# A change to a kernel

A Trainium2 kernel in Tile for eight cores. Each change is traced through the code before it is run; then its result is given, and at the end why.

## The inputs

From the reference program:

~~~python
kernel_name = 'mk_decoder_postln_d1_seqx_r8_ccca5e'
~~~

The reference program's inputs, by name, type and shape, before any split over the cores:

~~~text
x: bfloat16 [8, 128, 256]
fside_S2_0: bfloat16 [128]
ctx_2048: bfloat16 [8, 128, 256]
L0_attn_Wq: bfloat16 [256, 256]
L0_attn_bq: bfloat16 [256]
L0_attn_Bq: bfloat16 [16, 256]
L0_attn_Aq: bfloat16 [256, 16]
L0_attn_Wk: bfloat16 [256, 256]
L0_attn_bk: bfloat16 [256]
L0_attn_Bk: bfloat16 [16, 256]
L0_attn_Ak: bfloat16 [256, 16]
L0_attn_Wv: bfloat16 [256, 256]
L0_attn_bv: bfloat16 [256]
L0_attn_Bv: bfloat16 [16, 256]
L0_attn_Av: bfloat16 [256, 16]
L0_attn_Wo: bfloat16 [256, 256]
L0_attn_bo: bfloat16 [256]
L0_attn_Bo: bfloat16 [16, 256]
L0_attn_Ao: bfloat16 [256, 16]
L0_xattn_k: bfloat16 [16, 256]
L0_ffn_wg: bfloat16 [256, 8]
L0_ffn_w1: bfloat16 [8, 128, 256]
L0_ffn_w2: bfloat16 [8, 256, 128]
~~~

## The kernel

This version passes the check below.

~~~python
import concourse.bass as bass
import concourse.tile as tile
from concourse import mybir
from concourse.replica_groups import get_cc_xor_peer_info
F32 = mybir.dt.float32
BF = mybir.dt.bfloat16
ALU = mybir.AluOpType
ACTF = mybir.ActivationFunctionType
AX = mybir.AxisListType
ENG = mybir.EngineType
BIG = 1e30
EPS = 1e-5
def input_shard_spec():
    full = ("core_a", "core_b", "hbm")
    return {"x": (full, None, None), "ctx_2048": (full, None, None)}
def bcast(ap, axis, n):
    a = ap.unsqueeze(axis)
    shape = list(a.shape)
    shape[axis] = n
    return a.to_broadcast(shape)
def kernel(tc: tile.TileContext, ins: dict, outs: list) -> None:
    nc = tc.nc
    out = outs[0]
    pe, dve, act, pool, sp = nc.tensor, nc.vector, nc.scalar, nc.gpsimd, nc.sync
    with (
        tc.tile_pool(name="const", bufs=1) as cst,
        tc.tile_pool(name="ps", bufs=1, space=bass.MemoryType.PSUM) as psp,
        tc.manual_schedule(engines={ENG.PE, ENG.Activation, ENG.DVE, ENG.Pool, ENG.SP}),
    ):
        cnt = [0]
        def sb(shape, dtype=BF, name="t"):
            cnt[0] += 1
            return cst.tile(shape, dtype, name=f"{name}{cnt[0]}", tag=f"{name}{cnt[0]}")
        def ps(b, shape, dtype=F32):
            cnt[0] += 1
            return psp.tile(shape, dtype, name=f"ps{cnt[0]}", tag=f"bank{b}")
        def flip(t):
            a = t[:]
            return bass.AP(a.tensor, a.offset + 127, [list(a.ap[0]), [128, 2], [-1, 128]])
        def halves(ap):
            return ap.rearrange("p (c l) -> p c l", c=2)
        every = sb([128, 8, 256], BF, "every")
        x_sb = sb([128, 256], BF, "x")
        W = {n: sb([128, 2, 256], BF, "W" + n) for n in "qkvo"}
        Bqk = sb([64, 256], BF, "Bqk")
        At = [sb([128, 2, 64], BF, "A" + n) for n in "qk"]
        AzT = sb([128, 2, 256], BF, "AzT")
        uT = sb([128, 128], BF, "uT")
        Bv = sb([128, 256], BF, "Bv")
        Bo = sb([128, 256], BF, "Bo")
        Av = sb([128, 2, 128], BF, "Av")
        Ao = sb([128, 2, 128], BF, "Ao")
        bvo = sb([128, 2, 2], BF, "bvo")
        ident = sb([128, 128], BF, "ident")
        nident = sb([128, 128], BF, "nident")
        warm = sb([128, 256], BF, "warm")
        dve.memset(warm[:], 0.0)
        for t in range(2):
            dve.memset(At[t][:], 0.0)
        dve.memset(AzT[64:128], 0.0)
        dve.memset(uT[64:128, :], 1.0)
        dve.memset(Av[:], 0.0)
        dve.memset(Bv[:], 0.0)
        wv = lambda n: ins[f"L0_attn_W{n}"].rearrange("(c p) d -> p c d", p=128)
        aw = lambda n: ins[f"L0_attn_A{n}"].rearrange("(c p) r -> p c r", p=128)
        brow = lambda n: ins[f"L0_attn_b{n}"][:].unsqueeze(0)
        bcol = lambda n: ins[f"L0_attn_b{n}"].rearrange("(c p) -> p c", p=128)
        def dup_b(eng, t, n):
            src = ins[f"L0_attn_B{n}"][:, :]
            eng.dma_start(Bqk[32 * t:32 * t + 32, :], bass.AP(src.tensor, src.offset, [[0, 2], [256, 16], [1, 256]]))
        kap = ins["L0_xattn_k"][:, :]
        T = sb([128, 16, 256], BF, "T")
        kd = nc.dram_tensor("kd", [16, 384], BF, kind="Internal")
        ctx = sb([128, 256], BF, "ctx")
        c8 = nc.dram_tensor("c8", [8, 16, 256], BF, kind="Internal")
        w1 = sb([128, 8, 256], BF, "w1")
        x1r = sb([128, 8, 256], BF, "x1r")
        w2 = sb([128, 8, 2, 128], BF, "w2")
        wg = sb([128, 2, 8], BF, "wg")
        skip = sb([128, 1], BF, "skip")
        vones = sb([128, 16, 17], BF, "vones")
        ctxr = sb([128, 256], BF, "ctxr")
        sp.dma_start(x_sb[:], ins["x"].rearrange("b s d -> (b s) d"))
        act.dma_start(W["q"][:], wv("q"))
        dup_b(pool, 1, "k")
        dup_b(pool, 0, "q")
        pool.memset(ident[:], 1.0)
        pool.affine_select(out=ident[:], in_=ident[:], pattern=[[1, 128]], compare_op=ALU.is_equal,
                           fill=0.0, base=0, channel_multiplier=-1)
        sp.dma_start(W["k"][:], wv("k"))
        sp.dma_start(At[1][:, :, 32:48], aw("k"))
        act.dma_start(At[0][:, :, 0:16], aw("q"))
        act.preload_act_table_set("exp_and_friends")
        pool.dma_start(AzT[64:65, 0, :], brow("q"))
        pool.dma_start(AzT[64:65, 1, :], brow("k"))
        sp.dma_start(Av[:, :, 0:16], aw("v"))
        sp.dma_start(W["v"][:], wv("v"))
        pool.dma_start(Bv[0:16, :], ins["L0_attn_Bv"][:, :])
        sp.dma_start(ctx[:], ins["ctx_2048"].rearrange("b s d -> (b s) d"))
        sp.dma_start(W["o"][:], wv("o"))
        w2v = ins["L0_ffn_w2"].rearrange("e (p s) h -> p e s h", s=2)
        def late_loads():
            pool.dma_start(skip[:], ins["fside_S2_0"][:].unsqueeze(1))
            pool.dma_start(Ao[:, :, 32:48], aw("o"))
            pool.dma_start(Bo[32:48, :], ins["L0_attn_Bo"][:, :])
            pool.dma_start(wg[:], ins["L0_ffn_wg"].rearrange("(c p) e -> p c e", p=128))
            pool.memset(vones[:], 1.0)
            sp.dma_start(kd[:, 128:384], kap[:, :])
            sp.dma_start(kd[:, 0:128], warm[0:16, 0:128])
            sp.dma_start(bvo[:, 0, :], bcol("v"))
            sp.dma_start(w1[:], ins["L0_ffn_w1"].rearrange("e h d -> h e d"))
            sp.dma_start(c8[:, :, :], ins["ctx_2048"].rearrange("b (h i) d -> (b i) h d", i=8))
            sp.dma_start(bvo[:, 1, :], bcol("o"))
            kdap = kd[:, :]
            def load_t(h):
                sp.dma_start(T[:, h:h + 8, :],
                             bass.AP(kdap.tensor, kdap.offset + 384 * h + 1, [[1, 128], [384, 8], [1, 256]]))
            load_t(0)
            sp.dma_start(w2[:, 4:8], w2v[:, 4:8])
            load_t(8)
            c8ap = c8[:, :, :]
            def load_x1r(a, n):
                for h2 in range(2):
                    sp.dma_start(x1r[64 * h2:64 * h2 + 64, a:a + n, :].rearrange("p a l -> p (a l)"),
                                 bass.AP(c8ap.tensor, c8ap.offset + 2048 * h2 + 256 * a, [[0, 8], [4096, 8], [1, 256 * n]]))
            load_x1r(0, 2)
            load_x1r(2, 6)
        eo = sb([128, 2], F32, "eo")
        dve.reduce_sum(eo[:], ident[:].rearrange("p (a b d) -> p b a d", b=2, d=16), axis=AX.XY)
        nlo = sb([128, 1], F32, "nlo")
        dve.tensor_scalar(nlo[:], eo[:, 1:2], -1.0, None, ALU.mult)
        m8 = sb([128, 2, 8], F32, "m8")
        dve.memset(m8[:, 1, :], 3.0e38)
        epst = sb([128, 1], F32, "eps")
        dve.memset(epst[:], EPS)
        def warmup(b, n, w=128):
            pw = ps(b, [128, 256])
            for _ in range(n):
                pe.matmul(pw[:, 0:w], warm[:, 0:128], warm[:, 0:w], start=True, stop=True)
        def transposes(b, src, n=2):
            p = ps(b, [128, n, 128], BF)
            for c in range(n):
                pe.transpose(p[:, c, :], src(c), ident[:])
            return p
        warmup(7, 8, 256)
        p = transposes(0, lambda c: x_sb[:, c * 128:(c + 1) * 128])
        xT = sb([128, 2, 128], BF, "xT")
        dve.tensor_copy(xT[:], p[:])
        warmup(7, 3)
        WT = {n: sb([128, 2, 256], BF, "WT" + n) for n in "qkvo"}
        CR = sb([128, 3, 128], BF, "CR")
        ia = ident[:]
        ident_r = bass.AP(ia.tensor, ia.offset + 127, [list(ia.ap[0]), [-1, 128]])
        for j in range(3):
            dve.tensor_scalar(CR[:, j, :], ident_r, float(j == 1), -1.0 / 256, ALU.mult, ALU.add)
        CRr = [CR[:, 1:3, :].rearrange("p a b -> p (a b)"), CR[:, 0:2, :].rearrange("p a b -> p (a b)")]
        CI = sb([128, 128], BF, "CI")
        dve.tensor_scalar(CI[:], ident[:], -1.0 / 256, None, ALU.add)
        dve.memset(Ao[:], 0.0)
        dve.memset(Bo[:], 0.0)
        late_loads()
        def wtrans(b, n):
            p = ps(b, [128, 2, 256], BF)
            for oc in range(2):
                for dc in range(2):
                    pe.transpose(p[:, dc, oc * 128:(oc + 1) * 128], W[n][:, oc, dc * 128:(dc + 1) * 128], ident[:])
                yield p
        def atrans(b, t):
            p = ps(b, [64, 2, 128], BF)
            for c in range(2):
                pe.transpose(p[:, c, :], At[t][:, c, :], ident[:])
            act.mul(AzT[0:64, t, :], p[:].rearrange("p c o -> p (c o)"), 0.5)
        p = list(wtrans(1, "q"))[0]
        act.copy(WT["q"][:], p[:])
        wk_ = wtrans(2, "k")
        pbt = ps(3, [128, 2, 64], BF)
        for c in range(2):
            pe.transpose(pbt[:, c, :], Bqk[:, c * 128:(c + 1) * 128], ident[0:64, 0:64])
        next(wk_)
        pwk = next(wk_)
        BT = sb([128, 2, 64], BF, "BT")
        dve.tensor_copy(BT[:], pbt[:])
        for t in (0, 1):
            dve.tensor_copy(At[t][:, :, 32 * t + 16:32 * t + 32], At[t][:, :, 32 * t:32 * t + 16])
        dve.tensor_scalar(nident[:], ident[:], -1.0, None, ALU.mult)
        dve.tensor_copy(WT["k"][:], pwk[:])
        pu = ps(5, [64, 128])
        for c in range(2):
            pe.matmul(pu[:], BT[:, c, :], xT[:, c, :], start=c == 0, stop=c == 1)
        uhi = sb([64, 128], BF, "uhi")
        dve.tensor_copy(uhi[:], pu[:])
        dve.scalar_tensor_tensor(uT[0:64, :], uhi[:], nlo[0:64, :], pu[:], ALU.mult, ALU.add)
        gsum = sb([128, 16], F32, "gsum")
        dve.reduce_sum(gsum[:], ident[:].rearrange("p (a b) -> p a b", b=8), axis=AX.X)
        m16 = sb([128, 2, 8], F32, "m16")
        dve.reduce_sum(m16[:], ident[:].rearrange("p (a b i) -> p a i b", a=2, i=8), axis=AX.X)
        atrans(4, 0)
        atrans(6, 1)
        qT = sb([128, 2, 128], BF, "qT")
        kEO = sb([128, 2, 2, 128], BF, "kEO")
        pq = ps(0, [128, 2, 128])
        pk = [ps(1, [128, 128]), ps(3, [128, 128])]
        dst = {"q": [pq[:, 0, :], pq[:, 1, :]], "k": [pk[0][:], pk[1][:]]}
        ids = [ident[:], ident[:]]
        def lora_t(b, A, rhs, evac):
            p = ps(b, [128, 256])
            for c in range(2):
                pe.matmul(p[:] if rhs is CRr else p[:, c * 128:(c + 1) * 128], A[:, c, :], rhs[c], start=c == 0, stop=c == 1)
            AT = sb([128, 256], BF, "AT")
            evac(AT[:], p[:])
            return AT
        D = [slice(dc * 128, dc * 128 + 128) for dc in range(2)]
        def merged_w(p, n, dc, rhs, first):
            for oc in range(2):
                pe.matmul(p if rhs is CRr else p[:, oc * 128:(oc + 1) * 128], W[n][:, oc, D[dc]], rhs[oc],
                          start=first and oc == 0, stop=False)
        def merged_b(p, B, dc, AT, last):
            pe.matmul(p, B[:, D[dc]], AT[:], start=False, stop=last)
        def proj(n):
            for oc in range(2):
                O = slice(oc * 128, oc * 128 + 128)
                for dc in range(2):
                    pe.matmul(dst[n][oc], WT[n][:, dc, O], xT[:, dc, :], start=dc == 0 and (oc == 0 or n == "k"), stop=False)
        proj("q")
        proj("k")
        act.copy(flip(ctxr), halves(ctx[:]))
        ATv = lora_t(5, Av, ids, lambda o, p: act.mul(o, p, 0.5))
        for t, n in ((1, "k"), (0, "q")):
            for oc in range(2):
                O = slice(oc * 128, oc * 128 + 128)
                pe.matmul(dst[n][oc], AzT[:, t, O], uT[:], start=False, stop=oc == 1 or n == "k")
        for c in range(2):
            dve.tensor_tensor(kEO[:, c], bcast(pk[c][:], 1, 2), bcast(eo[:], 2, 128), ALU.mult)
        act.copy(qT[:], pq[:])
        pct = transposes(4, lambda c: ctxr[:, c * 128:(c + 1) * 128])
        pwv = ps(7, [128, 2, 256])
        for dc in range(2):
            merged_w(pwv[:, dc], "v", dc, ids, dc == 0)
        for dc in range(2):
            merged_b(pwv[:, dc], Bv, dc, ATv, dc == 1)
        act.copy(WT["v"][:], pwv[:])
        cT = sb([128, 2, 128], BF, "cT")
        dve.tensor_copy(cT[:], pct[:])
        w1T = sb([128, 2, 8, 128], BF, "w1T")
        w2T = sb([128, 8, 2, 128], BF, "w2T")
        m2 = sb([128, 8], F32, "m2")
        def w1put(p, j, e):
            for dc in range(2):
                pe.transpose(p[:, dc, j, :], w1[:, e, D[dc]], ident[:])
        def w1evac(eng, p, e):
            eng(w1T[:, :, e:e + 2, :], p)
        def w2put(p, j, e, ss=(0, 1)):
            for s in ss:
                pe.transpose(p[:, j, s, :], w2[:, e, s, :], ident[:])
        def w2evac(eng, p, j, e):
            if eng is act:
                act.activation(w2T[:, e], p[:, j], ACTF.Identity, bias=m2[:, e:e + 1])
            else:
                dve.tensor_scalar(w2T[:, e], p[:, j], m2[:, e:e + 1], None, ALU.add)
        mx = sb([128, 4, 4], BF, "mx")
        PT = sb([128, 4, 4, 128], BF, "PT")
        pS = [ps(b, [128, 4, 128]) for b in (2, 6, 0, 5)]
        R = [slice(32 * r, 32 * r + 32) for r in range(4)]
        def scores(c):
            for r in range(4):
                pe.matmul(pS[r][:, 2 * c:2 * c + 2, :], qT[R[r], c, :], kEO[R[r], c, :, :], start=c == 0, stop=c == 1,
                          tile_position=(32 * r, 0))
        scores(0)
        scores(1)
        def rmax(r):
            dve.reduce_max(mx[:, r, :], pS[r][:], axis=AX.X)
        pST = {}
        def st(rs):
            for r, b in rs:
                pST[r] = ps(b, [128, 4, 128])
            for j in range(4):
                for r, _ in rs:
                    pe.matmul(pST[r][:, j, :], kEO[R[r], j // 2, j % 2, :], qT[R[r], j // 2, :],
                              start=j == 0, stop=False, tile_position=(32 * r, 0))
        def submax(r):
            for j in range(4):
                pe.matmul(pST[r][:, j, :], mx[:, r, j:j + 1].to_broadcast([128, 128]), nident[:], start=False, stop=j == 3)
        def expo(r):
            act.activation(PT[:, r, :, :], pST[r][:], ACTF.Exp, scale=0.25)
        def av(r):
            for c in range(2):
                for b in range(2):
                    j = 2 * c + b
                    pe.matmul(pav(r)[:, j, :], PT[:, r, j, :], vones[:, 8 * c + 2 * r + b, :], start=j == 0, stop=j == 3)
        def half3(c, b):
            pe.matmul(pST3[c][:, b, :], kEO[R[3], c, b, :], qT[R[3], c, :], start=b == 0, stop=False, tile_position=(96, 0))
        def submax3(c):
            for b in range(2):
                j = 2 * c + b
                pe.matmul(pST3[c][:, b, :], mx[:, 3, j:j + 1].to_broadcast([128, 128]), nident[:], start=False, stop=b == 1)
            act.activation(PT[:, 3, 2 * c:2 * c + 2, :], pST3[c][:], ACTF.Exp, scale=0.25)
        rmax(0)
        st(((0, 3), (1, 1)))
        ATo = lora_t(4, Ao, CRr, lambda o, p: act.mul(o, p, 0.5))
        pv = ps(7, [128, 256])
        for c in range(2):
            pe.matmul(pv[:, c * 128:(c + 1) * 128], bvo[:, 0, c:c + 1].to_broadcast([128, 128]), ident[:], start=c == 0, stop=False)
        for dc in range(2):
            pe.matmul(pv[:], xT[:, dc, :], WT["v"][:, dc, :], start=False, stop=dc == 1)
        act.copy(vones[:, :, 0:16], pv[:].rearrange("p (h d) -> p h d", d=16))
        submax(0)
        expo(0)
        pST[2] = ps(4, [128, 4, 128])
        pST3 = [ps(b, [128, 2, 128]) for b in (2, 7)]
        for j in range(4):
            pe.matmul(pST[2][:, j, :], kEO[R[2], j // 2, j % 2, :], qT[R[2], j // 2, :], start=j == 0, stop=False,
                      tile_position=(64, 0))
            if j < 2:
                half3(0, j)
        rmax(1)
        submax(1)
        half3(1, 0)
        half3(1, 1)
        expo(1)
        rmax(2)
        submax(2)
        pw0 = ps(6, [128, 2, 2, 128], BF)
        for u in range(2):
            w1put(pw0, u, u)
        expo(2)
        for c in range(2):
            dve.reduce_max(mx[:, 3, 2 * c:2 * c + 2], pS[3][:, 2 * c:2 * c + 2], axis=AX.X)
        submax3(0)
        bof = sb([128, 2], F32, "bof")
        dve.tensor_copy(bof[:], bvo[:, 1, :])
        xTb = sb([128, 2, 128], BF, "xTb")
        for c in range(2):
            dve.tensor_scalar(xTb[:, c, :], xT[:, c, :], bof[:, c:c + 1], None, ALU.add)
        submax3(1)
        crep = sb([128, 2, 16, 8, 8], BF, "crep")
        for c in range(2):
            pool.tensor_copy(crep[:, c].rearrange("p h j i -> p (h j) i"), bcast(cT[:, c, :], 2, 8))
        Rwp = sb([128, 8, 2, 8], BF, "Rwp")
        skf = sb([128, 1], F32, "skf")
        pool.tensor_copy(skf[:], skip[:])
        avg = sb([128, 1], BF, "avg")
        pool.memset(avg[:], -1.0 / 256)
        sel = sb([128, 2, 8, 8], BF, "sel")
        pool.tensor_copy(sel[:], bcast(m16[:], 2, 8))
        w2s = sb([128, 8, 128], BF, "w2s")
        def w2sum(es):
            pool.tensor_tensor(w2s[:, es], w2[:, es, 0, :], w2[:, es, 1, :], ALU.add)
        pool.dma_start(w2[:, 0:4], w2v[:, 0:4])
        w2sum(slice(4, 8))
        pwo = [ps(b, [128, 256]) for b in (5, 0)]
        pa01 = ps(3, [128, 2, 4, 17])
        pa2 = ps(1, [128, 84])
        pwg = pa2[:, 68:84].rearrange("p (c e) -> p c e", c=2)
        pa = {2: pa2[:, 0:68].rearrange("p (j d) -> p j d", j=4), 3: ps(7, [128, 4, 17])[:]}
        def pav(r):
            return pa01[:, r] if r < 2 else pa[r]
        av(0)
        av(1)
        merged_w(pwo[0][:], "o", 0, CRr, True)
        av(2)
        for d in range(2):
            for c in range(2):
                pe.matmul(pwg[:, d, :], (CI[:] if c == d else CR[:, 0, :]), wg[:, c, :], start=d == 0 and c == 0,
                          stop=d == 1 and c == 1)
        merged_b(pwo[0][:], Bo, 0, ATo, True)
        av(3)
        merged_w(pwo[1][:], "o", 1, CRr, True)
        merged_b(pwo[1][:], Bo, 1, ATo, True)
        act.copy(WT["o"][:, 0], pwo[0][:])
        poT = [ps(2, [128, 128]), ps(4, [128, 128])]
        OC = [slice(0, 128), slice(128, 256)]
        def residual(oc):
            for c in range(2):
                pe.matmul(poT[oc][:], CRr[c][:, OC[oc]], xTb[:, c, :], start=c == 0, stop=False)
        residual(0)
        residual(1)
        act.preload_act_table_set("abs_reciprocal_sqrt_and_small")
        a_sb = sb([128, 2, 4, 32], BF, "a")
        rec = {r: sb([128, 4], F32, "rec") for r in range(4)}
        def recip(r):
            dve.reciprocal(rec[r][:], pav(r)[:, :, 16])
        def normalise(r):
            dve.tensor_tensor(a_sb[:, :, r, :].rearrange("p c (b d) -> p c b d", d=16),
                              pav(r)[:, :, 0:16].rearrange("p (c b) d -> p c b d", b=2),
                              bcast(rec[r][:].rearrange("p (c b) -> p c b", b=2), 3, 16), ALU.mult)
        recip(0)
        recip(1)
        recip(2)
        normalise(0)
        normalise(1)
        normalise(2)
        recip(3)
        wgc = sb([128, 2, 2, 8], BF, "wgc")
        dve.tensor_copy(wgc[:, :, 0, :], pwg)
        normalise(3)
        dve.tensor_tensor(wgc[:, :, 1, :], pwg, wgc[:, :, 0, :], ALU.subtract)
        dve.tensor_copy(WT["o"][:, 1], pwo[1][:])
        pairm = sb([128, 8], F32, "pairm")
        dve.tensor_tensor(pairm[:], gsum[:, 0:8], gsum[:, 8:16], ALU.add)
        pat = transposes(3, lambda c: a_sb[:, c].rearrange("p r e -> p (r e)"))
        aT = sb([128, 2, 128], BF, "aT")
        dve.tensor_copy(aT[:], pat[:])
        w1evac(dve.tensor_copy, pw0[:], 0)
        Gs = sb([128, 16, 8], BF, "Gs")
        dve.tensor_scalar(Gs[:], bcast(gsum[:], 2, 8), skf[:], None, ALU.mult)
        pw23 = ps(7, [128, 2, 4, 128], BF)
        w1put(pw23, 0, 4)
        w1put(pw23, 1, 5)
        pw1 = ps(1, [128, 2, 2, 128], BF)
        w1put(pw1, 0, 2)
        w1put(pw1, 1, 3)
        for c in range(2):
            for oc in range(2):
                pe.matmul(poT[oc][:], WT["o"][:, c, OC[oc]], aT[:, c, :], start=False, stop=c == 1)
        w1put(pw23, 2, 6)
        w1put(pw23, 3, 7)
        pda = ps(0, [128, 4, 2, 128], BF)
        w2put(pda, 0, 4)
        w2put(pda, 1, 5, (0,))
        vT = [sb([128, 128], BF, "vT") for _ in range(2)]
        dve.tensor_copy(vT[0][:], poT[0][:])
        act.copy(vT[1][:], poT[1][:])
        w1evac(act.copy, pw1[:], 2)
        z1 = transposes(5, lambda c: vT[c][:])
        w2put(pda, 1, 5, (1,))
        w2put(pda, 2, 6)
        z1v = z1[:].rearrange("p c l -> p (c l)")
        def sumsq(p, name):
            junk = sb(list(p.shape), BF, name + "j")
            ss = sb([128, 1], F32, name + "s")
            act.activation(junk[:], p, ACTF.Square, scale=1.0 / 16, accum_out=ss[:])
            return ss
        def rstd(ss, bias, name):
            rs = sb([128, 1], F32, name + "r")
            act.activation(rs[:], ss[:], ACTF.Abs_reciprocal_sqrt, bias=bias)
            return rs
        ss1 = sumsq(z1v, "ln1")
        rs1 = rstd(ss1, epst[:], "ln1")
        rm = sb([128, 8], BF, "rm")
        y1 = sb([128, 256], BF, "y1")
        act.mul(flip(y1), z1[:], rs1[:])
        KV = sb([128, 2, 16, 8, 8], BF, "KV")
        def kvmul(hh, c, eng=dve):
            v = lambda t: t.rearrange("p (a h) j i -> p a h j i", a=2)[:, :, 4 * hh:4 * hh + 4]
            eng.tensor_tensor(v(KV[:, c]), v(crep[:, c]), v(bcast(vT[c][:].rearrange("p (h i) -> p h i", i=8), 2, 8)),
                              ALU.mult)
        kvmul(0, 0)
        kvmul(0, 1)
        kvmul(1, 0)
        kvmul(1, 1, pool)
        dve.tensor_scalar(rm[:], pairm[:], rs1[:], None, ALU.mult)
        Z = sb([128, 8, 256], BF, "Z")
        py = {}
        def conv(b, g, parts=((0, 0), (0, 1), (1, 0), (1, 1))):
            if g not in py:
                py[g] = ps(b, [128, 2, 256])
            for c, u in parts:
                for h2 in range(2):
                    h = 8 * h2 + 2 * g + u
                    pe.matmul(py[g][64 * h2:64 * h2 + 64, u, 128 * c:256], KV[:, c, h].rearrange("p j i -> p (j i)"),
                              T[:, h, 0:256 - 128 * c], start=u == 0 and c == 0, stop=u == 1 and c == 1,
                              tile_position=(0, 64 * h2))
        def evacy(g):
            yb = sb([128, 2, 256], BF, "yb")
            act.copy(yb[:], py[g][:])
            return yb
        def gatez(g, yb=None, us=((0, 2),)):
            for a, b in us:
                S = slice(2 * g + a, 2 * g + b)
                dve.tensor_tensor(Z[:, S, :], (yb or py[g])[:, a:b], x1r[:, S, :], ALU.mult)
        def isum(g, us=((0, 1),)):
            for uu in us:
                for c, u in [(c, u) for c in range(2) for u in uu]:
                    pr = 2 * g + u
                    pe.matmul(px[c][:].rearrange("o (a p i) -> o a p i", a=2, p=8)[:, :, pr, :], Z[:, pr, D[c]],
                              Rwp[:, pr, :, :], start=False, stop=pr == 7)
        def plus(t, first):
            for c in range(2):
                pe.matmul(px[c][:], t[:, D[c]], ident[:], start=first, stop=False)
        conv(3, 0, ((0, 0), (0, 1)))
        conv(1, 1, ((0, 0),))
        conv(3, 0, ((1, 0), (1, 1)))
        conv(1, 1, ((0, 1), (1, 0), (1, 1)))
        conv(2, 2)
        prr = ps(6, [128, 8])
        pe.matmul(prr[:], sel[:].rearrange("p a j i -> p (a j i)"), rm[:], start=True, stop=True)
        conv(4, 3)
        gatez(0)
        sk = sb([128, 256], BF, "sk")
        yb1 = evacy(1)
        yb2 = evacy(2)
        yb3 = evacy(3)
        pool.tensor_tensor(sk[:], y1[:], ctx[:], ALU.mult)
        w2sum(slice(0, 4))
        dve.tensor_tensor(Rwp[:],
                          bcast(gsum[:].rearrange("p (a j) -> p a j", j=8), 1, 8),
                          bcast(bcast(prr[:], 2, 2), 3, 8), ALU.mult)
        gatez(1, yb1)
        pg = ps(3, [128, 256])
        pe.matmul(pg[:], Gs[:].rearrange("p a b -> p (a b)"), sk[:], start=True, stop=True)
        px = [ps(b, [128, 128]) for b in (1, 5)]
        plus(y1, True)
        isum(0)
        w2put(pda, 3, 7)
        gatez(2, yb2)
        sks = sb([128, 256], BF, "sks")
        dve.tensor_tensor(sks[:], pg[:], ctx[:], ALU.mult)
        gatez(3, yb3, ((0, 1), (1, 2)))
        isum(1)
        pdb = ps(6, [128, 4, 2, 128], BF)
        w2put(pdb, 0, 0)
        w2put(pdb, 1, 1)
        isum(2)
        w2put(pdb, 2, 2)
        plus(sks, False)
        pm = ps(2, [128, 8])
        def means(es):
            for e in es:
                pe.matmul(pm[:, e:e + 1], w2s[:, e, :], avg[:], start=e == 4, stop=e == 3)
        isum(3, ((0,),))
        isum(3, ((1,),))
        means(range(4, 8))
        means(range(4))
        w2put(pdb, 3, 3)
        w1evac(act.copy, pw23[:, :, 0:2], 4)
        w1evac(dve.tensor_copy, pw23[:, :, 2:4], 6)
        pool.memset(every[:], 0.0)
        xT2 = [sb([128, 128], BF, "xT2") for _ in range(2)]
        act.copy(xT2[0][:], px[0][:])
        dve.tensor_copy(xT2[1][:], px[1][:])
        pz = [ps(b, [128, 128]) for b in (3, 4)]
        def centre():
            for c in range(2):
                for d in range(2):
                    pe.matmul(pz[d][:], (CI[:] if c == d else CR[:, 2 - 2 * c, :]), xT2[c][:], start=c == 0, stop=c == 1)
        centre()
        pgate = ps(1, [128, 8])
        for c in range(2):
            for j in range(2):
                pe.matmul(pgate[:], xT2[c][:], wgc[:, c, j, :], start=c == 0 and j == 0, stop=c == 1 and j == 1)
        pf = [ps(b, [128, 128]) for b in (7, 5)]
        for c in range(2):
            for d in range(2):
                pe.matmul(pf[d][:], xT2[c][:], (CI[:] if c == d else CR[:, 0, :]), start=c == 0, stop=False)
        z2T = [sb([128, 128], BF, "z2T") for _ in range(2)]
        act.copy(m2[:], pm[:])
        w2evac(act, pda, 0, 4)
        dve.tensor_copy(z2T[0][:], pz[0][:])
        act.copy(z2T[1][:], pz[1][:])
        w2evac(act, pda, 1, 5)
        w2evac(act, pda, 2, 6)
        w2evac(act, pda, 3, 7)
        sq = sb([128, 2, 128], BF, "sq")
        for c in range(2):
            pool.tensor_tensor(sq[:, c, :], z2T[c][:], z2T[c][:], ALU.mult)
        hT = sb([128, 8, 128], BF, "hT")
        ph = [ps(b, [128, 2, 128]) for b in (3, 4, 2)]
        def hid(g, u, dc):
            pe.matmul(ph[g][:, u, :], w1T[:, dc, 2 * g + u, :], z2T[dc][:], start=u == 0 and dc == 0, stop=False)
        ph.append(ps(1, [128, 2, 128]))
        dve.max(m8[:, 0, :], pgate[:])
        g2 = sb([128, 8], F32, "g2")
        dve.match_replace(g2[:], m8[:, :, 0:4], pgate[:], -3.0e38)
        neg = sb([128, 8], BF, "neg")
        dve.tensor_scalar(neg[:], g2[:], -3.0e38, -BIG, ALU.not_equal, ALU.mult)
        def hidden(g, us=(0, 1)):
            for u in us:
                for dc in range(2):
                    hid(g, u, dc)
        def mask(g):
            for u in range(2):
                e = 2 * g + u
                pe.matmul(ph[g][:, u, :], neg[:, e:e + 1].to_broadcast([128, 128]), ident[:], start=False, stop=u == 1)
        for dc in range(2):
            for u in range(2):
                hid(0, u, dc)
        hidden(1)
        for e in range(4):
            w2evac(dve, pdb, e, e)
        eps3 = sb([128, 1], F32, "eps3")
        def relu(g):
            H = hT[:, 2 * g:2 * g + 2, :]
            if g != 2:
                act.activation(H, ph[g][:], ACTF.Relu)
            else:
                dve.tensor_scalar(H, ph[g][:], 0.0, None, ALU.max)
        mask(0)
        relu(0)
        mask(1)
        relu(1)
        hidden(2)
        mask(2)
        relu(2)
        pss = ps(0, [128, 1])
        for c in range(2):
            pe.matmul(pss[:], sq[:, c, :], avg[:], start=c == 0, stop=c == 1)
        hidden(3)
        mask(3)
        relu(3)
        dve.tensor_scalar(eps3[:], pss[:], -EPS, EPS * EPS, ALU.mult, ALU.add)
        def output(c, es):
            for e in es:
                rhs = w2T[:, e].rearrange("h s p -> h p s")[:, 64 * c:64 * c + 64]
                pe.matmul(pf[c][:], hT[:, e, :], rhs, start=False, stop=e == 7)
        output(0, (0, 1))
        output(1, (0, 1))
        output(0, (2, 3, 4, 5))
        output(1, (2, 3))
        output(0, (6, 7))
        output(1, range(4, 8))
        y3 = sb([128, 256], BF, "y3")
        with tc.collective(replica_groups=[list(range(8))], shared_outs=[every[:]], sems=1) as cc:
            ss3 = sumsq(pf[0][:], "ln3")
            dve.tensor_tensor(ss3[:], ss3[:], eps3[:], ALU.add)
            rs3 = rstd(sumsq(pf[1][:], "ln3"), ss3[:], "ln3")
            act.mul(y3[:, 0:128], pf[0][:], rs3[:])
            dve.tensor_scalar(y3[:, 128:256], pf[1][:], rs3[:], None, ALU.mult)
            sp.dma_start(out[0, :, :], y3[:])
            (recv,) = cc.sems
            for arm in tc.SwitchCoreId([ENG.Pool], n=128):
                rank = arm.logical % 8
                if rank:
                    peer = get_cc_xor_peer_info(arm.logical, rank)
                    cc.remote_dma(every[:, rank, :], y3[:], remote_sem=recv, pid=peer.peer_pid,
                                  routing_id=peer.peer_routing_id, dma_engine_mask=peer.peer_dma_mask)
                else:
                    cc.wait_entry_barrier(synchronizes=[every[:]])
                    total = 0
                    for r in range(1, 8):
                        total += bin(get_cc_xor_peer_info(arm.logical + r, r).peer_dma_mask).count("1")
                    cc.wait_inc(recv, total, acquire=[every[:]])
        sp.dma_start(out[1:8, :, :].rearrange("b s d -> s b d"), every[:, 1:8, :])
~~~

## The check

Each version is built for the chip and then run in the instruction-level simulator with its race detector on. The run must end, and the outputs must be finite and agree with the reference within bounds. A version can fail by a data race, a semaphore race, a deadlock, NaN or inf, wrong values, a read of memory that it has not written, or a refusal by the build. The simulator fills memory that was never written with NaN and refuses most reads of bytes that still belong to an earlier tile. Tile gives a tile its slot at its first write; tiles of one tag take their slots in the order in which the code first writes them, while other ready work may be reordered; a deadlock over slots is found when the kernel is built.

## Change 1, to the kernel above

~~~diff
--- before.py
+++ after.py
@@ -314,14 +314,13 @@
                 half3(0, j)
         rmax(1)
         submax(1)
+        expo(1)
+        rmax(2)
+        pw0 = ps(6, [128, 2, 2, 128], BF)
+        w1put(pw0, 0, 0)
+        submax(2)
         half3(1, 0)
         half3(1, 1)
-        expo(1)
-        rmax(2)
-        submax(2)
-        pw0 = ps(6, [128, 2, 2, 128], BF)
-        for u in range(2):
-            w1put(pw0, u, u)
         expo(2)
         for c in range(2):
             dve.reduce_max(mx[:, 3, 2 * c:2 * c + 2], pS[3][:, 2 * c:2 * c + 2], axis=AX.X)
@@ -345,6 +344,7 @@
         w2s = sb([128, 8, 128], BF, "w2s")
         def w2sum(es):
             pool.tensor_tensor(w2s[:, es], w2[:, es, 0, :], w2[:, es, 1, :], ALU.add)
+        pool.memset(every[:], 0.0)
         pool.dma_start(w2[:, 0:4], w2v[:, 0:4])
         w2sum(slice(4, 8))
         pwo = [ps(b, [128, 256]) for b in (5, 0)]
@@ -385,19 +385,20 @@
                               bcast(rec[r][:].rearrange("p (c b) -> p c b", b=2), 3, 16), ALU.mult)
         recip(0)
         recip(1)
-        recip(2)
         normalise(0)
         normalise(1)
+        recip(2)
+        recip(3)
         normalise(2)
-        recip(3)
+        normalise(3)
         wgc = sb([128, 2, 2, 8], BF, "wgc")
         dve.tensor_copy(wgc[:, :, 0, :], pwg)
-        normalise(3)
+        dve.tensor_copy(WT["o"][:, 1], pwo[1][:])
         dve.tensor_tensor(wgc[:, :, 1, :], pwg, wgc[:, :, 0, :], ALU.subtract)
-        dve.tensor_copy(WT["o"][:, 1], pwo[1][:])
         pairm = sb([128, 8], F32, "pairm")
         dve.tensor_tensor(pairm[:], gsum[:, 0:8], gsum[:, 8:16], ALU.add)
         pat = transposes(3, lambda c: a_sb[:, c].rearrange("p r e -> p (r e)"))
+        w1put(pw0, 1, 1)
         aT = sb([128, 2, 128], BF, "aT")
         dve.tensor_copy(aT[:], pat[:])
         w1evac(dve.tensor_copy, pw0[:], 0)
@@ -405,13 +406,13 @@
         dve.tensor_scalar(Gs[:], bcast(gsum[:], 2, 8), skf[:], None, ALU.mult)
         pw23 = ps(7, [128, 2, 4, 128], BF)
         w1put(pw23, 0, 4)
-        w1put(pw23, 1, 5)
         pw1 = ps(1, [128, 2, 2, 128], BF)
         w1put(pw1, 0, 2)
         w1put(pw1, 1, 3)
         for c in range(2):
             for oc in range(2):
                 pe.matmul(poT[oc][:], WT["o"][:, c, OC[oc]], aT[:, c, :], start=False, stop=c == 1)
+        w1put(pw23, 1, 5)
         w1put(pw23, 2, 6)
         w1put(pw23, 3, 7)
         pda = ps(0, [128, 4, 2, 128], BF)
@@ -524,7 +525,6 @@
         w2put(pdb, 3, 3)
         w1evac(act.copy, pw23[:, :, 0:2], 4)
         w1evac(dve.tensor_copy, pw23[:, :, 2:4], 6)
-        pool.memset(every[:], 0.0)
         xT2 = [sb([128, 128], BF, "xT2") for _ in range(2)]
         act.copy(xT2[0][:], px[0][:])
         dve.tensor_copy(xT2[1][:], px[1][:])
~~~

### Trace

1. The diff, in order.
 - Hunk 1: `expo(1)`, `rmax(2)` and the allocation of `pw0` (tag bank6) move ahead of `half3(1, 0)`, `half3(1, 1)`. `w1put(pw0, 0, 0)` now precedes `submax(2)`; `w1put(pw0, 1, 1)` leaves this place.
 - Hunk 2: `pool.memset(every[:], 0.0)` moves up, before `pool.dma_start(w2[:, 0:4], ...)`.
 - Hunk 3: `recip`, `normalise` and the `WT["o"][:, 1]` copy are reordered on DVE; `w1put(pw0, 1, 1)` lands after `pat`.
 - Hunk 4: `w1put(pw23, 1, 5)` moves after the `poT` matmuls.
 - Hunk 5: the old memset of `every` goes.

2. Bank 6 slot. The earlier bank6 tiles are `atrans(6, 1)` and then `pS[1]`, from `pS = [ps(b, ...) for b in (2, 6, 0, 5)]`. `pw0` first writes at `w1put(pw0, 0, 0)`, which needs `pS[1]` released. Its only reader is `rmax(1)`, which still stands before `submax(1)`. PE waits there for DVE `rmax(1)`, which waits on scores long issued. No cycle arises.

3. Does `pw0` being held longer block anybody? The next bank6 tile is `prr = ps(6, [128, 8])`, written after the `conv` calls. `pw0` is read by `w1evac(dve.tensor_copy, pw0[:], 0)`, before that. Between them PE writes `w1put(pw0, 1, 1)` after `pat`, ahead of the evacuation in code order. The evacuation reads both j = 0 and j = 1, both written by then.

4. `half3(1, ...)` and the group flags. `pST3[1]` is bank 7; its first write is now after `w1put(pw0, 0, 0)` and `submax(2)`. The preceding bank7 tile is `pv`, read by `act.copy(vones[:, :, 0:16], ...)`, which stands before `expo(0)` on ACT. `half3(1, 0)` waits on it; ACT has no wait on later PE work there. `half3(1, 0)` has start=True, `half3(1, 1)` start=False, then `submax3(1)` adds with stop at b = 1. `pST3[0]` in bank 2 is unchanged.

5. Could `expo(2)` on ACT suffer? `expo(1)` reads `pST[1]`, completed by `submax(1)`, still before it. `submax(2)` needs `mx[:, 2]` from `rmax(2)`, which precedes it in code; `pST[2]` was filled in the j loop with start at j = 0. `expo(2)` follows `submax(2)`. Producers precede readers.

6. Does a transpose between open groups clear bits? The Trainium skill's PSUM page says a 2-byte PE transpose clears its bank's bits. `pw0` is alone in bank 6, while the open groups lie in banks 4, 2 and 7. Writing j = 1 of `pw0` much later clears bits only, not the data of j = 0. The `pw23` tile in bank 7 is likewise alone, after `pa[3]`.

7. `w1put(pw23, 0, 4)` first writes bank 7 after `recip(3)` and `normalise(3)` have read `pa[3]`. Both still stand before. `pw1` in bank 1 follows `pa2`, whose readers are `recip(2)`, `normalise(2)` and the two `wgc` instructions. All stand earlier on DVE, and none waits on PE work beyond `pat`. `pat` in bank 3 takes over `pa01`, read by `normalise(0)` and `normalise(1)`.

8. The `wgc` pair: slot 0 is copied first, then the subtraction reads it; the `WT["o"]` copy between them reads `pwo[1]` in bank 0, finished before. `pda` in bank 0 is first written after the `poT` matmuls, which wait on that copy. `rec[r]` is written before each `normalise(r)`: 0, 1, then 2, 3 with reciprocals first.

9. `w1put(pw23, 1, 5)` writes index 1; `w1evac(act.copy, pw23[:, :, 0:2], 4)` reads it far below. The order 0, 1, 2, 3 stays.

10. The early memset: `every` is [128, 8, 256] in its own tag. Is it still before remote writes? `cc.wait_entry_barrier(synchronizes=[every[:]])` stands in the Pool arm for rank 0, and `shared_outs=[every[:]]` names it. The memset remains earlier on Pool, locally complete sooner. Nothing between touches `every`. The remote sends come after the same `y3`.

11. Does the memset delay a Pool dependency into a cycle? Before `pool.dma_start(w2[:, 0:4], ...)` it waits on nothing new, so w2's half merely starts later. Consumers are `w2sum(slice(0, 4))` and `w2put(pdb, ...)`, which wait for it.

12. Weighing. The change is a reordering with no new operand, size or tile. The riskiest new access is `w1put(pw0, 1, 1)`, closed by `w1evac(dve.tensor_copy, pw0[:], 0)` standing after it and `prr` later still. The forecast is a pass, with small doubt over the entry barrier's handling of the earlier memset.

Verdict before the run: it passes the check (chance of passing: 91 in 100).

### Result

The version passed the check.

## Why change 1 passed

A near version read memory that it had not written, or went out of bounds:

~~~text
concourse.bass_interp.WorkerFailure: Worker process crashed during simulation: 1 (exit code 1), 2 (exit code 1), 3 (exit code 1), 4 (exit code 1), 5 (exit code 1), 6 (exit code 1), 7 (exit code 1), 8 (exit code 1)
Worker 1 raised RuntimeError: Attempt to read data for psum tensor ps80_347 (id: 27) accessed memory that's potentially conflicting with
- ps69_293 (line 36, id: 17)
(The other workers' errors are in this exception's `raised`, and on stderr.)
~~~

From that version to this one:

~~~diff
--- before.py
+++ after.py
@@ -345,4 +345,5 @@
         def w2sum(es):
             pool.tensor_tensor(w2s[:, es], w2[:, es, 0, :], w2[:, es, 1, :], ALU.add)
+        pool.memset(every[:], 0.0)
         pool.dma_start(w2[:, 0:4], w2v[:, 0:4])
         w2sum(slice(4, 8))
@@ -398,4 +399,5 @@
         dve.tensor_tensor(pairm[:], gsum[:, 0:8], gsum[:, 8:16], ALU.add)
         pat = transposes(3, lambda c: a_sb[:, c].rearrange("p r e -> p (r e)"))
+        w1put(pw0, 1, 1)
         aT = sb([128, 2, 128], BF, "aT")
         dve.tensor_copy(aT[:], pat[:])
@@ -404,5 +406,4 @@
         dve.tensor_scalar(Gs[:], bcast(gsum[:], 2, 8), skf[:], None, ALU.mult)
         pw23 = ps(7, [128, 2, 4, 128], BF)
-        w1put(pw0, 1, 1)
         w1put(pw23, 0, 4)
         pw1 = ps(1, [128, 2, 2, 128], BF)
@@ -525,5 +526,4 @@
         w1evac(act.copy, pw23[:, :, 0:2], 4)
         w1evac(dve.tensor_copy, pw23[:, :, 2:4], 6)
-        pool.memset(every[:], 0.0)
         xT2 = [sb([128, 128], BF, "xT2") for _ in range(2)]
         act.copy(xT2[0][:], px[0][:])
~~~

The place most open to failure is `pw0`, whose second half is now transposed long after the first. Its reader is `w1evac(dve.tensor_copy, pw0[:], 0)`, which copies all of `pw0`. `w1put(pw0, 1, 1)` stands just after `pat`, before that copy, so both halves hold `pw0`'s own transposes when DVE reads.

The near version has the same split, but its `w1put(pw0, 1, 1)` stands after `pw23 = ps(7, ...)`, below the `w1evac`. There the copy reads a half that `pw0` has not written. The message reports a read of a PSUM tensor conflicting with an earlier tile. The pair is `pw0` against `pS[1]`, the previous holder of `bank6`: counting the `cnt[0] += 1` of `sb` and `ps` in code order gives `pS[1]` the name `ps69` and `pw0` the name `ps80`, the two names in the message. Among the differing lines this is also the only one that puts a PSUM read before its write. The rule comes from the check and the message: bytes not yet rewritten still belong to the earlier tile.

The memset of `every` also differs. It is SBUF and does not fit a PSUM message. In the passing version it stays on Pool, ahead of the collective that names `every` in `shared_outs` and `wait_entry_barrier(synchronizes=[every[:]])`.

On a chip. No chip run of this version is shown, and a pass in the simulator leaves that open.

The trace in hindsight. Step 3 decided it: "The evacuation reads both j = 0 and j = 1, both written by then." Step 12 names the same access.

Step 8 holds: the `WT["o"]` copy does stand between the two `wgc` instructions in the new order. Step 7 holds too: the listed DVE readers wait on `av` and `pwg` matmuls, which precede `pat`.

Step 6 is false where it counts bank 7 among the open groups. `half3(1, 0)` opens `pST3[1]` only after `w1put(pw0, 0, 0)`, and `av(3)` has closed its group in bank 7 before `w1put(pw0, 1, 1)`. Step 3 is inexact at "written after the `conv` calls": `conv(4, 3)` stands below the `prr` matmul. Both conclusions hold, since `pw0` is alone in bank 6 and its evacuation stands above `prr`.

The pass settles, in the simulator, step 12's doubt over the earlier memset.

To carry over. When one half of a PSUM tile's writes is moved later, find the copy that reads the whole tile and check that every part is written above it in the code.
